# A change to a kernel

A Trainium2 kernel in raw Bass. Each change is traced through the code before it is run; then its result is given, and at the end why.

## The inputs

From the reference program:

~~~python
kernel_name = 'mk_sandwich_d2_jaxref_r4_1eff1b'
~~~

The reference program's inputs, by name, type and shape:

~~~text
L0_attn_x: float32 [8, 1024, 256]
L0_attn_Wq1: float32 [256, 256]
L0_attn_Wq2: float32 [256, 256]
L0_attn_Wk1: float32 [256, 256]
L0_attn_Wk2: float32 [256, 256]
L0_attn_Wv: float32 [256, 512]
L0_attn_Wo: float32 [512, 256]
L0_attn_lq1: float32 [16, 16]
L0_attn_lk1: float32 [16, 16]
L0_attn_lq2: float32 [16, 16]
L0_attn_lk2: float32 [16, 16]
L0_ffn_W1: float32 [1024, 256]
L0_ffn_b1: float32 [1024]
L0_ffn_W2: float32 [256, 1024]
L0_ffn_b2: float32 [256]
L1_attn_W1: float32 [256, 512]
L1_attn_b1: float32 [512]
L1_attn_W2: float32 [256, 256]
L1_attn_b2: float32 [256]
L1_attn_conv_shared_weight: float32 [16, 15]
L1_ffn_gate_w: float32 [16, 256]
L1_ffn_gate_b: float32 [16]
L1_ffn_We1: float32 [16, 256, 128]
L1_ffn_be1: float32 [16, 128]
L1_ffn_We2: float32 [16, 128, 256]
L1_ffn_be2: float32 [16, 256]
L1_ffn_We3: float32 [16, 256, 128]
L1_ffn_be3: float32 [16, 128]
L1_ffn_ws1: float32 [256, 256]
L1_ffn_bs1: float32 [256]
L1_ffn_ws2: float32 [256, 256]
L1_ffn_bs2: float32 [256]
L1_ffn_ws3: float32 [256, 256]
L1_ffn_bs3: float32 [256]
~~~

## The kernel

This version passes the check below. Parts that the changes do not touch are left out, as marked.

~~~python
import math
from contextlib import ExitStack
import concourse.bass as bass
from concourse import mybir
F32, BF16, U32, F32R = mybir.dt.float32, mybir.dt.bfloat16, mybir.dt.uint32, mybir.dt.float32r
ALU, ACT, AX = mybir.AluOpType, mybir.ActivationFunctionType, mybir.AxisListType
P = 128
B, S, E = 8, 1024, 256
H, D = 16, 16
VD = 2 * D
VC = VD
VO = VD + 1
EC = E // P
GT = 4
GN = GT * P
G = B * S // GN
GB = S // GN
SB = S // P
MATS = 4
# ... lines 20 to 23 left out
NE, NG, INTER, NSH = 16, 4, 128, 2
NX = NE + NSH
EPG = NE // NG
TT = 2 * P
EPS = 1e-5
LAM_INIT = 0.8 - 0.6 * math.exp(-0.3 * (12 - 1))
MASKED = -1e30
BIG = 1e30
class Chain:
    def __init__(self, eng, sem, per_turn=0):
        self.eng, self.sem, self.per, self.base, self.n = eng, sem, per_turn, 0, 0
    def turn(self, g):
        assert self.n in (0, self.per), (self.n, self.per)
        self.base, self.n = g * self.per, 0
    def mark(self, ins):
        ins.then_inc(self.sem, 1)
        self.n += 1
    def wait(self):
        self.eng.wait_ge(self.sem, self.base + self.n)
    def link(self, ins):
        self.mark(ins)
        self.wait()
# ... lines 46 to 69 left out
class Mem:
    def __init__(self, nc, ctx, tag):
        self.nc, self.ctx, self.tag, self.own = nc, ctx, tag, []
    def sb(self, name, shape, dt=F32):
        return self.ctx.enter_context(self.nc.sbuf_tensor(f"{self.tag}_{name}", shape, dt))
    def ps(self, name, shape=(P, 512)):
        return self.ctx.enter_context(self.nc.psum_tensor(f"{self.tag}_{name}", list(shape), F32))
    def sem(self, name):
        self.own.append(self.nc.semaphore(f"{self.tag}_{name}").__enter__())
        return self.own[-1]
# ... lines 80 to 96 left out
def bcast(ap, shape):
    return ap.to_broadcast(shape)
# ... lines 99 to 220 left out
def project(nc, I, C, x_in, parts, values):
# ... lines 222 to 224 left out
    with ExitStack() as ctx:
# ... lines 226 to 229 left out
        stats, mv, var, rstd = m.sb("stats", [P, GT, 6]), m.sb("mv", [P, GT, 2]), m.sb("var", [P, GT]), m.sb("rstd", [P, GT])
# ... lines 231 to 233 left out
        TQ = 4
# ... lines 235 to 237 left out
        tp = [m.ps(f"tp{i}") for i in range(2)]
# ... lines 239 to 268 left out
        def _(pool):
# ... lines 270 to 272 left out
                nc.gpsimd.tensor_tensor(rstd[:], var[:], C["neghalf"][:, 0:GT], ALU.pow).then_inc(rstd_ready, 1)
            def ternary(n, q):
                w, exact = (C[k][:].rearrange("p c n -> p (c n)")[:, q * TW:(q + 1) * TW] for k in (("w1t", "w1r"), ("w2t", "w2r"))[n])
                done = Chain(pool, tern_steps)
# ... lines 277 to 365 left out
        def _(pe):
            def transposes(g):
                pe.wait_ge(xn_ready, g + 1)
                if g:
                    pe.wait_ge(xl_ready, g * EC)
                for c in range(EC):
                    for t in range(GT):
                        ins = nc.tensor.transpose(tp[c][:, t * P:(t + 1) * P], xn[:, t, c * P:(c + 1) * P], C["ident"][:])
                    ins.then_inc(tp_ready, 1)
# ... lines 375 to 401 left out
def attend(nc, I, C, parts, values, heads):
    PARTS6 = [(0, 0), (0, 1), (1, 0), (1, 1), (0, 2), (2, 0)]
    KR = len(PARTS6) * D
    SL = 4
    T = B * H // 2
    HB = GN // P
# ... lines 408 to 413 stand in the diff
    NST = NGR * len(BLOCKS)
    DIAG = [g for g, (half, j, off) in enumerate(GROUPS) if j >= HB * half]
    SUMS = [HB * 2, NGR]
    ITEMS = [(a, mp, i, c) for a in range(2) for mp in range(2) for k in range(HB)
             for i, c in ((HB + k, 0), (k, 0), (HB + k, 1))]
    NI = len(ITEMS)
    NM = 4 * SB
    RING = [("max", n) for n in range(NI)]
    for before, step in ((35, ("turn", 0)), (6, ("rows", 0)), (4, ("turn", 1))):
        RING.insert(before, step)
    RING_AT = [20, 22, 22, 22, 24, 25, 25, 26, 28, 29, 30, 31, 33, 34, 34, 37, 37, 37, 39, 39, 40, 41, 42, 42, 46, 47,
# ... lines 425 to 441 stand in the diff
    with ExitStack() as ctx:
        m = Mem(nc, ctx, "att")
        ops = m.sb("ops", [KR + 3, SL, 2, MATS, S], BF16)
        va = m.sb("va", [P, SL, 2, SB, VC])
        pr = m.sb("p", [P, R, 4, GN])
        mcol = m.sb("mcol", [P, 2, 2, NM])
        mneg = m.sb("mneg", [NM, 2, P])
        mpart = m.sb("mpart", [NM, 3, P], BF16)
# ... lines 450 to 468 stand in the diff
        block = ctx.enter_context(nc.Block())
        @block.sync
# ... lines 471 to 476 stand in the diff
                sp.dma_start(va[:, s].rearrange("p a t v -> p a (t v)"), vd[t]).then_inc(loaded[s], 16)
            def place(t, s):
                sp.wait_ge(mp_ready, t + 1)
                for k in range(3):
                    for a in range(2):
# ... lines 482 to 496 stand in the diff
                    load(t + 3, (t + 3) % SL)
                if t + 1 < T:
                    place(t + 1, (t + 1) % SL)
# ... lines 500 to 509 stand in the diff
                a, mp, i, c = ITEMS[n]
                k, s = RING_NO["max", t, n], t % SL
                if k >= NB:
                    pe.wait_ge(ring_read, k - NB + 1)
                w, diag = min(GN, (i + 1) * P - c * GN), i // HB == c
                ins = nc.tensor.matmul(ring[k % NB][:, 0:w], ops[0:KR, s, a, mp, i * P:(i + 1) * P],
                                       ops[0:KR, s, a, 2 + mp, c * GN:c * GN + w], start=True, stop=not diag)
                if diag:
                    ins = nc.tensor.matmul(ring[k % NB][:, w - P:w], C["identb"][:], C["mask"][:], start=False, stop=True)
                ins.then_inc(ring_ready, 1)
            def max_rows(t):
                k = RING_NO["rows", t, 0]
                pe.wait_ge(max_joined, t + 1)
                pe.wait_ge(ring_read, k - NB + 1)
                nc.tensor.transpose(ring[k % NB][0:NM, 0:P], mcol[:, t % 2, 0], C["ident"][:]).then_inc(ring_ready, 1)
            def turn_sums(t, x):
                k = RING_NO["turn", t, x]
                pe.wait_ge(o_copied, 2 * t + x + 1)
                pe.wait_ge(ring_read, k - NB + 1)
                for b in range(HB):
                    ins = nc.tensor.transpose(ring[k % NB][:, b * P:(b + 1) * P], ot[:, x, b * P:(b + 1) * P], C["ident"][:])
                ins.then_inc(ring_ready, 1)
            def scores(t, n):
                (half, j, off), (a, mp), s = GROUPS[n // 4], BLOCKS[n % 4], t % SL
                if t * NST + n >= NS:
                    pe.wait_ge(exp_done, t * NST + n - NS + 1)
                nc.tensor.matmul(stp[(t * NST + n) % NS][:, off:GN], ops[:, s, a, 2 + mp, j * P:(j + 1) * P],
                                 ops[:, s, a, mp, half * GN + off:(half + 1) * GN], start=True, stop=True).then_inc(st_ready, 1)
            def pv(t, g):
                half, j, off = GROUPS[g]
                if j == 0 and (t or not half):
                    pe.wait_ge(o_copied, 2 * t + 1 - half)
                pe.wait_ge(exp_done, t * NST + 4 * g + 4)
                if g in DIAG:
                    pe.wait_ge(masked, t * len(DIAG) + DIAG.index(g) + 1)
                for b, (a, mp) in enumerate(BLOCKS):
                    row = b * VC
                    ins = nc.tensor.matmul(op[row:row + VC, off:GN], va[:, t % SL, a, j, :], pr[:, g % R, b, off:GN],
                                           start=(j == 0), stop=(j == HB * (half + 1) - 1), tile_position=(0, row))
                ins.then_inc(pv_done, 1)
            pe.wait_ge(loaded[0], LOADS)
# ... lines 551 to 566 stand in the diff
                            if PV_AT[g] == late * NST + n and 0 <= t - late < T:
# ... lines 568 to 574 stand in the diff
                                elif kind == "rows":
                                    max_rows(pair)
                                else:
                                    turn_sums(pair, x)
        @block.scalar
        def _(act):
            def copy_o(t, x):
                act.wait_ge(pv_done, t * NGR + SUMS[x])
# ... lines 583 to 588 stand in the diff
                    off = GROUPS[g][2]
                    if t < T:
                        if b == 0 and t * NGR + g >= R:
                            act.wait_ge(pv_done, t * NGR + g - R + 1)
                        act.wait_ge(st_ready, t * NST + n + 1)
                        act.activation(pr[:, g % R, b, off:GN], stp[(t * NST + n) % NS][:, off:GN], ACT.Exp, scale=SCALE).then_inc(exp_done, 1)
                    for x in range(2):
                        late, at_ = divmod(COPY_AT[x], NST)
                        if n == at_ and 0 <= t - late < T:
# ... lines 598 to 631 stand in the diff
                        d = pr[:, g % R, :, off:off + P]
                        pool.affine_select(out=d, in_=d, compare_op=ALU.is_ge, fill=0.0, base=0,
                                           pattern=[[0, 4], [1, P]], channel_multiplier=-1).then_inc(masked, 1)
        @block.vector
        def _(v):
            mc, nch = Chain(v, mp_steps, 3), Chain(v, norm_steps, 2)
            def reduce_item(t, n):
                a, mp, i, c = ITEMS[n]
                k, col = RING_NO["max", t, n], (2 * a + mp) * SB + i
                v.wait_ge(ring_ready, k + 1)
                v.tensor_reduce(mcol[:, t % 2, c, col:col + 1], ring[k % NB][:, 0:min(GN, (i + 1) * P - c * GN)],
                                AX.X, ALU.max).then_inc(ring_read, 1)
                if n == NI - 1:
                    join_chunks(t, k)
            def join_chunks(t, k):
                v.wait_ge(ring_read, k + 1)
                one, two = (mcol[:, t % 2, c].rearrange("p (h i) -> p h i", i=SB)[:, :, HB:SB] for c in range(2))
                v.tensor_tensor(one, one, two, ALU.max).then_inc(max_joined, 1)
            def max_parts(t):
# ... lines 651 to 655 left out
                v.tensor_scalar(mneg[:, 0], ring[k % NB][0:NM, 0:P], -1.0, None, ALU.mult).then_inc(ring_read, 1)
                v.wait_ge(ring_read, k + 1)
# ... lines 658 to 663 left out
            def norm(t, x):
# ... lines 665 to 667 left out
                if k >= 2:
                    v.wait_ge(joined, 2 * (k - 1))
                if k:
                    v.wait_ge(ring_read, RING_NO["turn", t - 1 + x, 1 - x] + 1)
                o = ring[no % NB][:].rearrange("p (b m w) -> p b m w", b=HB, m=4)
                nch.link(v.reciprocal(rl[:], o[:, :, :, VR]))
                lam = C["neglam"][:, 2 * t:2 * t + 2]
                nch.link(v.tensor_tensor(rl[:, :, 1:4:2], rl[:, :, 1:4:2], bcast(lam.unsqueeze(1), [P, HB, 2]), ALU.mult))
                v.tensor_tensor(o12[:, k % 2], o[:, :, :, 0:VR], bcast(rl[:].unsqueeze(3), [P, HB, 4, VR]), ALU.mult).then_inc(ring_read, 1)
# ... lines 677 to 685 stand in the diff
                        if kind == "max":
                            reduce_item(pair, x)
                        elif kind == "rows":
                            max_parts(pair)
                        else:
                            norm(pair, x)
class Power:
    def __init__(self, C, before):
        self.asked, self.told, self.C, self.before = C["var_ready"], C["rstd_ready"], C, before
    def request(self, ins):
        ins.then_inc(self.asked, 1)
    def receive(self, v, k):
        v.wait_ge(self.told, self.before + k + 1)
    def ask(self, v, ins, k):
        self.request(ins)
        self.receive(v, k)
    def serve(self, nc, pool, var, rstd, k):
# ... lines 703 to 711 stand in the diff
    order = [(g, c) for g in range(2) for c in range(HC)] + [(0, HC + c) for c in range(EC)]
    for g in range(G):
        order += [(g + 2, c) for c in range(HC) if g + 2 < G] + [(g + 1, HC + c) for c in range(EC) if g + 1 < G]
    before = {one: n for n, one in enumerate(order)}
    last = {}
    for n, (g, c) in enumerate(order):
        last[g, c] = max([k for k in range(n) if order[k][1] % 2 == c % 2], default=None)
    return order, before, last
def merge_and_ffn(nc, I, C, heads, x_in, x_out):
    HC = H * VD // P
# ... lines 722 to 732 stand in the diff
        yn, yb, yf, xo = m.sb("yn", [P, GT, E]), m.sb("yb", [P, GT, E]), m.sb("yf", [P, GT, E]), m.sb("xo", [P, 2, GT, E])
        stats, mv = m.sb("stats", [P, 3, GT, 6]), m.sb("mv", [P, 3, GT, 2])
# ... lines 735 to 750 stand in the diff
        block = ctx.enter_context(nc.Block())
# ... lines 752 to 758 stand in the diff
                sp.wait_ge(out_ready, g + 1)
                sp.dma_start(at(og, g), xo[:, g % 2]).then_inc(x_stored[g % 2], 16)
            for g in range(2):
# ... lines 762 to 774 stand in the diff
                if g + 4 < G:
                    sp.wait_ge(x1_ready, g + 3)
                    load_x(g + 4)
            store(G - 1)
            for r in range(2):
                sp.wait_ge(x_stored[r], 16 * G // 2)
# ... lines 781 to 791 stand in the diff
            def bank_free(g, c):
                was = last[g, c]
                if was is None:
                    return
                pe.wait_ge(tp_copied, was + 1)
                if chunks[was][1] >= HC:
# ... lines 798 to 807 stand in the diff
                if g and t % 2 == 0:
                    pe.wait_ge(ya_read, 4 * (g - 1) + 2 * (t // 2) + 2)
                for c in range(HC):
                    ins = nc.tensor.matmul(ya[t // 2][:, t % 2 * E:(t % 2 + 1) * E], mt[:, c, t * P:(t + 1) * P],
                                           C["wo"][:, c], start=(c == 0), stop=(c == HC - 1))
                ins.then_inc(ya_ready, 1)
            def turn_x(g):
                pe.wait_ge(xn_ready, g + 1)
                for c in range(EC):
                    bank_free(g, HC + c)
                    for t in range(GT):
                        ins = nc.tensor.transpose(tp[c % 2][:, t * P:(t + 1) * P], xn[:, g % 2, t, c * P:(c + 1) * P], C["ident"][:])
                    ins.then_inc(tp_ready, 1)
# ... lines 821 to 846 left out
            for g in range(G):
# ... lines 848 to 856 left out
                        turn_x(g + 1)
                for t in range(GT):
# ... lines 859 to 869 stand in the diff
            def x_group(g):
                for c in range(EC):
                    act.wait_ge(tp_ready, turned(g, HC + c))
                    act.activation(xt[:, g % 2, c].bitcast(F32R), tp[c % 2][:], ACT.Copy).then_inc(tp_copied, 1)
            def scaled(dst, src, n, t):
                return act.activation(dst, src, ACT.Identity, bias=nmr[:, n, t:t + 1], scale=rstd[:, n, t:t + 1])
            def norm_merged(g):
                act.wait_ge(ya_scale, g + 1)
                if g:
                    act.wait_ge(x1_ready, g)
                for t in range(GT):
                    scaled(yn[:, t], ya[t // 2][:, t % 2 * E:(t % 2 + 1) * E], 0, t).then_inc(ya_read, 1)
            def norm_x(g):
                act.wait_ge(x1_scale, g + 1)
                if g >= 2:
                    act.wait_ge(tp_ready, turned(g - 2, NTP - 1))
                for t in range(GT):
                    ins = scaled(xn[:, g % 2, t], x1[:, g % 3, t], 1, t)
                ins.then_inc(xn_ready, 1)
# ... lines 889 to 895 left out
            def gelu(g, n):
                act.wait_ge(hid_ready, g * FM + n + 1)
                if g:
# ... lines 899 to 916 stand in the diff
                    if ahead and n in (0, 2):
                        merged(g + 2, n)
                        merged(g + 2, n + 1)
                    gelu(g, n)
                    if n == 3 and g + 1 < G:
                        norm_x(g + 1)
                    if n == 4 and g:
# ... lines 924 to 952 stand in the diff
            def scales(n, k, ready):
                power.receive(v, k)
                v.scalar_tensor_tensor(out=nmr[:, n], in0=mv[:, n, :, 0], scalar=-1.0, in1=rstd[:, n], op0=ALU.mult, op1=ALU.mult).then_inc(ready, 1)
            def merged_stats(g):
                v.wait_ge(ya_ready, (g + 1) * GT)
                spread(0, lambda t: ya[t // 2][:, t % 2 * E:(t % 2 + 1) * E])
            def merged_add(g):
                v.wait_ge(ya_read, 4 * (g + 1))
# ... lines 961 to 963 left out
                v.tensor_tensor(x1[:, g % 3], xs[:, g % 2], yn[:], ALU.add).then_inc(x1_ready, 1)
                v.wait_ge(x1_ready, g + 1)
                spread(1, lambda t: x1[:, g % 3, t])
            def x_low(g):
                for c in range(EC):
                    v.wait_ge(tp_copied, turned(g, HC + c))
                    v.tensor_tensor(xl[:, g % 2, c].bitcast(F32R), tp[c % 2][:], xt[:, g % 2, c], ALU.subtract).then_inc(xl_ready, 1)
# ... lines 971 to 973 left out
            def finish_stats(g):
                if g:
                    v.wait_ge(yf_ready, g)
                for n in range(2):
                    v.wait_ge(yo_ready, g * GT + 2 * n + 2)
                    v.tensor_tensor(yb[:, 2 * n:2 * n + 2], yo[n][:].rearrange("p (t e) -> p t e", t=2),
                                    bcast(C["b2"][:].unsqueeze(1), [P, 2, E]), ALU.add).then_inc(yo_read, 1)
# ... lines 981 to 985 left out
                    v.wait_ge(x_stored[g % 2], 16 * (g // 2))
                v.tensor_tensor(xo[:, g % 2], x1[:, g % 3], yf[:], ALU.add).then_inc(out_ready, 1)
# ... lines 988 to 1015 stand in the diff
                    low_part(g, n)
                if g + 1 < G:
                    x_low(g + 1)
                low_part(g, 5)
                low_part(g, 6)
                if g:
                    finish(g - 1)
# ... lines 1023 to 1030 stand in the diff
            finish_stats(G - 1)
            scales(2, nth["c", G - 1], y_scale)
            finish(G - 1)
def convolve(nc, I, C, x_in, x_out):
# ... lines 1035 to 1040 left out
    with ExitStack() as ctx:
# ... lines 1042 to 1051 left out
        stats, mv, var, rstd = m.sb("stats", [P, SB, 6]), m.sb("mv", [P, SB, 2]), m.sb("var", [P, SB]), m.sb("rstd", [P, SB])
        tap, yo = [m.ps(f"tap{i}") for i in range(NTL)], [m.ps(f"yo{i}") for i in range(2)]
        ap, gpp = m.ps("a"), m.ps("g")
        tp = [ap, gpp]
        x_loaded, x_stored = m.sems("x_loaded", 2), m.sems("x_stored", 2)
        (edges, in_stats, tap_done, out_stats, xn_ready, tp_ready, tp_copied, a_ready, g_ready, sig_done, glu_done,
# ... lines 1058 to 1064 stand in the diff
        @block.sync
        def _(sp):
            def body(b, i, r, left):
# ... lines 1068 to 1077 left out
            for dst, src, sem in expert_weights(I, C):
                sp.dma_start(dst, src).then_inc(sem, 16)
            turns(sp, B, 2, body)
            for r in range(2):
                sp.wait_ge(x_stored[r], 16 * (B // 2 + 1))
# ... lines 1083 to 1091 left out
        def _(pe):
            pe.wait_ge(C["s_conv"], 64)
            pe.wait_ge(edges, 2 + EC * NT)
            def gates(b):
                pe.wait_ge(xn_ready, b + 1)
                wait_pos(pe, glu_done, b * NTL)
                wait_pos(pe, sig_done, b * NTL)
                for n, (c, h) in enumerate(TILES):
                    wait_pos(pe, tp_copied, b * NTL + n - 1)
                    for t in range(GT):
                        ins = nc.tensor.transpose(tp[n % 2][:, t * P:(t + 1) * P], xn[:, h * GT + t, c * P:(c + 1) * P], C["ident"][:])
                    ins.then_inc(tp_ready, 1)
                pe.wait_ge(tp_copied, (b + 1) * NTL)
# ... lines 1105 to 1156 left out
                    v.tensor_scalar(dg[:, c, k], C["ident"][:], C["filt"][:, c, k:k + 1], None, ALU.mult).then_inc(edges, 1)
# ... lines 1158 to 1230 left out
def experts(nc, I, C, x_in, x_out):
    NT2 = (2 * B * S + NE * (TT - 1)) // TT
    REG = B * S + TT
    DUMP = NE * REG
    LEAST = 2 * B * S // TT
    NDUMP = NT2 - LEAST
    SPARE = DUMP - LEAST * TT
    TQ = TT // P
    XB = 4
    RW = E + XB
    XN, YB = 4, 3
    W3, W2, BE2, BI = 2 * INTER, 4 * INTER, 4 * INTER + E, 4 * INTER + 2 * E
    rows = nc.dram_tensor("moe_rows", (DUMP + NDUMP * TT, RW), F32, kind="Internal").ap()
    outs = nc.dram_tensor("moe_outs", (2 * B * S + XB * TT, E), F32, kind="Internal").ap()
    with ExitStack() as ctx:
        m = Mem(nc, ctx, "moe")
        sh = m.sb("sh", [P, G, GT, E])
        work = m.sb("work", [P, 2 * GT * E + XN * 2 * GT * RW + 2 * EC * GN + 4 * GN])
# ... lines 1249 to 1261 left out
        yo, sg, hg = second.take("r t e", r=XB, t=TQ, e=E), second.take("r n", r=2, n=TT), second.take("r n", r=2, n=TT)
# ... lines 1263 to 1268 left out
        stats, mv, var, rstd = m.sb("stats", [P, GT, 6]), m.sb("mv", [P, GT, 2]), m.sb("var", [P, GT]), m.sb("rstd", [P, 2, GT])
# ... lines 1270 to 1278 left out
        pos, base = m.sb("pos", [P, GT, NE]), m.sb("base", [P, NE])
# ... lines 1280 to 1283 left out
        steps, tile_no = m.sb("steps", [P, B * S // TT]), m.sb("tile_no", [P, 1])
# ... lines 1285 to 1291 left out
        tp, rt, ct, h1, h3 = bank[0:2], bank[2], bank[3], bank[4:6], bank[6:8]
# ... lines 1293 to 1296 left out
        (consts, own_steps, scale_ready, xn_ready, tp_ready, xt_ready, lg_ready, lg_shift, exp_done, weighed, sel_ready, cum_ready, slots_ready,
         h1_ready, h3_ready, silu_done, h_done, y_ready, sh_ready, zeros_stored, tab_ready, tabt_ready, rows_ready, w13_ready,
         xgt_ready, tx_ready, hx_ready, sx_done, gx_done, yx_ready, yo_ready, ids_set, ids_ready, yn_ready, out_ready) = (m.sem(n) for n in (
            "consts", "own_steps", "scale_ready", "xn_ready", "tp_ready", "xt_ready", "lg_ready", "lg_shift", "exp_done", "weighed", "sel_ready",
            "cum_ready", "slots_ready", "h1_ready", "h3_ready", "silu_done", "h_done", "y_ready", "sh_ready", "zeros_stored",
            "tab_ready", "tabt_ready", "rows_ready", "w13_ready", "xgt_ready", "tx_ready", "hx_ready", "sx_done", "gx_done",
            "yx_ready", "yo_ready", "ids_set", "ids_ready", "yn_ready", "out_ready"))
        power = Power(C, 4 * G + 2 * B)
        xw, sw = C["xw"], C["sw"]
        NC = 13
        xg_in = x_in.rearrange("(g t p) e -> g p t e", p=P, t=GT)
        yin = outs[0:2 * B * S].rearrange("(g t p k) e -> g p t k e", p=P, t=GT, k=2)
        og = x_out.rearrange("(g t p) e -> g p t e", p=P, t=GT)
        block = ctx.enter_context(nc.Block())
        @block.sync
        def _(sp):
# ... lines 1313 to 1323 left out
            for n in range(NDUMP):
                sp.dma_start(rows[DUMP + n * TT:DUMP + (n + 1) * TT].rearrange("(p t) e -> p (t e)", t=TQ), zero[:].rearrange("p t e -> p (t e)")).then_inc(zeros_stored, 16)
            for g in range(G - 2):
                sp.wait_ge(xn_ready, 2 * g + 2)
# ... lines 1328 to 1353 left out
        def _(pool):
            pool.memset(zero[:, :, 0:E], 0.0).then_inc(consts, 1)
            pool.iota(zero[:, :, E:RW], [[1, TQ], [TT, XB]], base=2 * B * S, channel_multiplier=TQ, allow_small_or_imprecise_dtypes=True).then_inc(consts, 1)
# ... lines 1357 to 1359 left out
            pool.iota(rev[:], [[-1, NE]], base=NE, channel_multiplier=0, allow_small_or_imprecise_dtypes=True).then_inc(consts, 1)
# ... lines 1361 to 1411 left out
        def _(pe):
# ... lines 1413 to 1419 left out
                        ins = nc.tensor.transpose(tp[c][:, t * P:(t + 1) * P], xn[:, g % XN, 0, t, c * P:(c + 1) * P], C["ident"][:])
# ... lines 1421 to 1472 left out
                ins = nc.tensor.matmul(tp[0][0:1, n * P:n * P + NT2], tab[0:NT2, n:n + 1], C["ident"][0:NT2, 0:NT2], start=True, stop=True)
# ... lines 1474 to 1476 left out
            def turn(i):
# ... lines 1478 to 1482 left out
                        ins = nc.tensor.transpose(tx[i % 2][:, c * TT + t * P:c * TT + (t + 1) * P], xg[:, i % XB, t, c * P:(c + 1) * P], C["ident"][:])
# ... lines 1484 to 1516 left out
        def _(act):
# ... lines 1518 to 1528 left out
            def normal(g):
# ... lines 1530 to 1532 left out
                for k in range(2):
                    for t in range(GT):
                        ins = act.activation(xn[:, g % XN, k, t, 0:E], xs[:, g % 2, t], ACT.Identity, bias=nmr[:, g % 2, t:t + 1],
                                             scale=rstd[:, g % 2, t:t + 1])
# ... lines 1537 to 1588 left out
        def _(v):
# ... lines 1590 to 1658 left out
            def keep(g):
# ... lines 1660 to 1719 left out
            def biased(i, one):
# ... lines 1721 to 1723 left out
                v.tensor_tensor(yo[:, i % XB], yx[i % 2][:].rearrange("p (t e) -> p t e", t=TQ),
                                bcast(part_of(one, BE2, BE2 + E).unsqueeze(1), [P, TQ, E]), ALU.add).then_inc(yo_ready, 1)
# ... lines 1726 to 1762 left out
def program(nc, I, out):
    with ExitStack() as ctx:
        m = Mem(nc, ctx, "c")
        C = {
            "filt": m.sb("filt", [P, EC, K]), "neglam": m.sb("neglam", [P, B * H]),
            "ident": m.sb("ident", [P, P]), "fold": m.sb("fold", [P, 2 * VO]),
            "thr": m.sb("thr", [P, 2, 2]), "identb": m.sb("identb", [P, P], BF16), "mask": m.sb("mask", [P, P], BF16),
            "tri_g": m.sb("tri_g", [P, NG, NG]), "neghalf": m.sb("neghalf", [P, H * GT]),
            "s_qkv": m.sem("s_qkv"), "s_ffn": m.sem("s_ffn"), "s_conv": m.sem("s_conv"), "s_moe": m.sem("s_moe"), "go": m.sem("go"),
            "var_ready": m.sem("var_ready"), "rstd_ready": m.sem("rstd_ready"),
            "sw": m.sb("sw", [P, NSH, 2 * EC * INTER + E]),
            "xb1": m.sb("xb1", [P, NX]), "xb3": m.sb("xb3", [P, NX]), "bs2": m.sb("bs2", [P, E]),
            "gw": m.sb("gw", [P, EC, NE]), "gb": m.sb("gb", [P, GT, NE]),
# ... lines 1776 to 1782 stand in the diff
            ffn = Mem(nc, until_ffn, "f")
            C["wo"], C["b1"], C["b2"] = ffn.sb("wo", [P, H * VD // P, E]), ffn.sb("b1", [P, FM]), ffn.sb("b2", [P, E])
# ... lines 1785 to 1836 left out
~~~

## The check

Each version is built for the chip and then run in the instruction-level simulator with its race detector on. The run must end, and the outputs must be finite and agree with the reference within bounds. A version can fail by a data race, a semaphore race, a deadlock, NaN or inf, wrong values, a read of memory that it has not written, or a refusal by the build. The simulator fills memory that was never written with NaN and refuses most reads of bytes that still belong to an earlier tile.

## Change 1, to the kernel above

~~~diff
--- before.py
+++ after.py
@@ -408,6 +408,7 @@
     SCALE = 1.0 / math.sqrt(D)
     VR = VC - 1
     R, NB, NS = 6, 4, 3
+    FIRST_BY_SP = 3
     GROUPS = [(half, j, max(0, j - HB * half) * P) for half in (1, 0) for j in range(HB * (half + 1))]
     NGR = len(GROUPS)
     BLOCKS = [(a, mp) for a in range(2) for mp in range(2)]
@@ -425,17 +426,16 @@
                47, 47, 48, 49, 49, 50, 51, 52, 53, 53, 54, 55, 55, 57, 59, 60, 60, 60, 61, 61, 64, 65, 65, 67, 67]
     PV_AT = [10, 10, 15, 21, 27, 27, 35, 35, 38, 44, 48, 48]
     COPY_AT = [35, 48]
-    JOIN_BEFORE = {0: 0, 2: 1}
+    SCALE_AT = 2
     def ring_step(t, k):
         kind, n = RING[k]
         pair = {"max": t + 2, "rows": t + 1, "turn": t - n}[kind]
-        return (kind, pair, n) if 0 <= pair < T else None
+        return (kind, pair, n) if 0 <= pair < T and (kind, t) != ("rows", -1) else None
     RING_NO = {}
     for n in range(NI):
         RING_NO["max", 0, n] = n
-        RING_NO["max", 1, n] = NI + 1 + n
     RING_NO["rows", 0, 0] = NI
-    for t in range(T + 1):
+    for t in range(-1, T + 1):
         for k in range(len(RING)):
             if ring_step(t, k):
                 RING_NO.setdefault(ring_step(t, k), len(RING_NO))
@@ -450,19 +450,21 @@
         ot = m.sb("ot", [P, 2, GN])
         rl = m.sb("rl", [P, HB, 4])
         o12 = m.sb("o12", [P, 2, HB, 4, VR])
-        ofin = m.sb("ofin", [P, 2, 2, SB, VD])
-        osum = m.sb("osum", [P, 2, HB, VC // 2])
+        ofin = m.sb("ofin", [P, 2, SB, 2, VD])
+        od = m.sb("od", [P, 2, 2, HB, VD])
+        osum = m.sb("osum", [P, 2, 2, HB, VC // 2])
+        orms = m.sb("orms", [P, 2, HB])
         ring = [m.ps(f"ring{i}") for i in range(NB)]
         stp = [m.ps(f"st{i}") for i in range(NS)]
         op = m.ps("pv")
         loaded, max_placed, o_stored = m.sems("loaded", SL), m.sems("max_placed", SL), m.sems("o_stored", 2)
         (ones_set, ring_ready, ring_read, max_joined, mp_steps, mp_ready, st_ready, exp_done, masked, pv_done, o_copied,
-         norm_steps, joined, summed, negated, head_ready) = (m.sem(n) for n in (
+         norm_steps, joined, summed, scaled, head_ready) = (m.sem(n) for n in (
              "ones_set", "ring_ready", "ring_read", "max_joined", "mp_steps", "mp_ready", "st_ready", "exp_done", "masked",
-             "pv_done", "o_copied", "norm_steps", "joined", "summed", "negated", "head_ready"))
+             "pv_done", "o_copied", "norm_steps", "joined", "summed", "scaled", "head_ready"))
         pd = parts.rearrange("k m (t a d) n -> t k d a m n", d=D, a=2)
         vd = values.rearrange("(t a) p n -> t p a n", a=2)
-        hd = heads.rearrange("(t a) p n -> t p a n", a=2)
+        hd = heads.rearrange("(b c) p (s h n) -> b h p c s n", c=GB, s=GT, h=H // 2)
         LOADS = 16 * (2 * len(PARTS6) * 2 + 1)
         PLACED = 16 * 6
         ctx.callback(cleared, nc, m)
@@ -471,6 +473,8 @@
         def _(sp):
             def load(t, s):
                 for n, (a, b) in enumerate(PARTS6):
+                    if t == 0 and n >= FIRST_BY_SP:
+                        continue
                     for side, part in ((0, a), (2, b)):
                         for mat in range(side, side + 2):
                             sp.dma_start(ops[n * D:(n + 1) * D, s, :, mat, :], pd[t, part, :, :, mat]).then_inc(loaded[s], 16)
@@ -482,15 +486,16 @@
                         sp.dma_start(ops[KR + k:KR + k + 1, s, a, 0:2, :], mpart[a * NM // 2:(a + 1) * NM // 2, k, :]).then_inc(max_placed[s], 16)
             def store(t, q):
                 sp.wait_ge(head_ready, 2 * (t + 1))
-                sp.dma_start(hd[t], ofin[:, q].rearrange("p a b v -> p a (b v)")).then_inc(o_stored[q], 16)
+                for c in range(GB):
+                    sp.dma_start(hd[t // (H // 2), t % (H // 2), :, c], ofin[:, q, c * GT:(c + 1) * GT].rearrange("p s a v -> p s (a v)")).then_inc(o_stored[q], 16)
             later = later_weights(I, C)
             for t in range(3):
                 load(t, t)
             sp.wait_ge(ones_set, 1)
             place(0, 0)
             for t in range(T):
-                if t >= 2:
-                    store(t - 2, t % 2)
+                if t >= 3:
+                    store(t - 3, (t - 3) % 2)
                 if t + 3 < T:
                     if t:
                         sp.wait_ge(pv_done, t * NGR)
@@ -500,10 +505,10 @@
                 if t < SL:
                     for dst, src, sem in later[t::SL]:
                         sp.dma_start(dst, src).then_inc(sem, 16)
-            for t in (T - 2, T - 1):
+            for t in (T - 3, T - 2, T - 1):
                 store(t, t % 2)
             for r in range(2):
-                sp.wait_ge(o_stored[r], 16 * (T // 2))
+                sp.wait_ge(o_stored[r], 16 * GB * (T // 2))
         @block.tensor
         def _(pe):
             def max_item(t, n):
@@ -551,16 +556,13 @@
             for n in range(NI):
                 max_item(0, n)
             max_rows(0)
-            pe.wait_ge(loaded[1], LOADS)
-            for n in range(NI):
-                max_item(1, n)
-            for t in range(T + 1):
-                if t < T:
+            for t in range(-1, T + 1):
+                if 0 <= t < T:
                     pe.wait_ge(max_placed[t % SL], PLACED * (t // SL + 1))
                 if t + 2 < T:
                     pe.wait_ge(loaded[(t + 2) % SL], LOADS * ((t + 2) // SL + 1))
                 for n in range(NST):
-                    if t < T:
+                    if 0 <= t < T:
                         scores(t, n)
                     for late in (1, 0):
                         for g in range(NGR):
@@ -568,7 +570,7 @@
                                 pv(t - late, g)
                     for late in (1, 0):
                         for k in range(len(RING)):
-                            if RING_AT[k] == late * NST + n and t >= late and ring_step(t - late, k):
+                            if RING_AT[k] == late * NST + n and t >= late - 1 and ring_step(t - late, k):
                                 kind, pair, x = ring_step(t - late, k)
                                 if kind == "max":
                                     max_item(pair, x)
@@ -583,6 +585,10 @@
                 if t:
                     act.wait_ge(ring_read, RING_NO["turn", t - 1, x] + 1)
                 act.activation(ot[:, x], op[:], ACT.Copy).then_inc(o_copied, 1)
+            for n in range(FIRST_BY_SP, len(PARTS6)):
+                for side in (0, 2):
+                    for mat in range(side, side + 2):
+                        act.dma_start(ops[n * D:(n + 1) * D, 0, :, mat, :], pd[0, PARTS6[n][side // 2], :, :, mat]).then_inc(loaded[0], 16)
             for t in range(T + 1):
                 for n in range(NST):
                     g, b = n // 4, n % 4
@@ -598,34 +604,45 @@
                             copy_o(t - late, x)
         @block.gpsimd
         def _(pool):
-            def join(t, x):
+            done = Chain(pool, summed)
+            steps = Chain(pool, scaled)
+            def add_up(t, x):
+                k = 2 * t + x
+                pool.wait_ge(ring_read, RING_NO["turn", t, x] + 1)
+                both = o12[:, k % 2].rearrange("p b (a m) w -> p a b m w", a=2)
+                for a in range(2):
+                    pool.tensor_tensor(od[:, 0, a, :, 0:VR], both[:, a, :, 0], both[:, a, :, 1], ALU.add).then_inc(joined, 1)
+                pool.wait_ge(joined, 2 * k + 2)
+                done.link(pool.tensor_tensor(od[:, 1, :, :, 0:VR], od[:, 0, :, :, 0:VR], od[:, 0, :, :, 0:VR], ALU.mult))
+                done.mark(pool.tensor_copy(osum[:, :, :, :, VR // 2:], od[:, :, :, :, VR // 2:VR // 2 + 1]))
+                done.link(pool.tensor_tensor(osum[:, :, :, :, 0:VR // 2], od[:, :, :, :, 0:VR // 2], od[:, :, :, :, VR // 2 + 1:VR], ALU.add))
+                for w in (8, 4, 2, 1):
+                    done.link(pool.tensor_tensor(osum[:, :, :, :, 0:w], osum[:, :, :, :, 0:w], osum[:, :, :, :, w:2 * w], ALU.add))
+            def scale(t, x):
                 k, q, half = 2 * t + x, t % 2, 1 - x
-                pool.wait_ge(ring_read, RING_NO["turn", t, x] + 1)
                 if t >= 2:
-                    pool.wait_ge(o_stored[q], 16 * (t // 2))
-                both = o12[:, k % 2].rearrange("p b (a m) w -> p a b m w", a=2)
-                here = ofin[:, q, :, half * HB:(half + 1) * HB]
-                for a in range(2):
-                    pool.tensor_tensor(here[:, a, :, 0:VR], both[:, a, :, 0], both[:, a, :, 1], ALU.add).then_inc(joined, 1)
-                pool.wait_ge(joined, 2 * k + 2)
-                if k:
-                    pool.wait_ge(head_ready, k)
-                more = Chain(pool, summed)
-                more.base = 5 * k
-                pool.tensor_copy(osum[:, :, :, VR // 2:], here[:, :, :, VR // 2:VR // 2 + 1]).then_inc(summed, 1)
-                more.n += 1
-                more.link(pool.tensor_tensor(osum[:, :, :, 0:VR // 2], here[:, :, :, 0:VR // 2], here[:, :, :, VR // 2 + 1:VR], ALU.add))
-                for w in (8, 4, 2):
-                    more.link(pool.tensor_tensor(osum[:, :, :, 0:w], osum[:, :, :, 0:w], osum[:, :, :, w:2 * w], ALU.add))
-                pool.tensor_scalar(osum[:, :, :, 0:2], osum[:, :, :, 0:2], -1.0, None, ALU.mult).then_inc(negated, 1)
-                pool.wait_ge(negated, k + 1)
-                pool.tensor_tensor(here[:, :, :, VR:], osum[:, :, :, 0:1], osum[:, :, :, 1:2], ALU.add).then_inc(head_ready, 1)
+                    pool.wait_ge(o_stored[q], 16 * GB * (t // 2))
+                total, square = osum[:, 0, :, :, 0], osum[:, 1, :, :, 0]
+                keep = 1.0 / (1.0 - LAM_INIT) ** 2
+                steps.mark(pool.tensor_scalar(od[:, 0, :, :, VR], total, -1.0, None, ALU.mult))
+                steps.link(pool.tensor_tensor(orms[:], total, total, ALU.mult))
+                steps.link(pool.tensor_tensor(orms[:], orms[:], square, ALU.add))
+                steps.link(pool.tensor_scalar(orms[:], orms[:], keep / VD, keep * EPS, ALU.mult, ALU.add))
+                steps.link(pool.tensor_tensor(orms[:], orms[:], C["neghalf"][:, 0:2 * HB].rearrange("p (a b) -> p a b", a=2), ALU.pow))
+                pool.tensor_tensor(ofin[:, q, half * HB:(half + 1) * HB].rearrange("p b a v -> p a b v"), od[:, 0], bcast(orms[:].unsqueeze(3), [P, 2, HB, VD]),
+                                   ALU.mult).then_inc(head_ready, 1)
+                pool.wait_ge(head_ready, k + 1)
             pool.memset(ops[KR:KR + 3, :, :, 2:4, :].rearrange("p s a m n -> p (s a) (m n)"), 1.0).then_inc(ones_set, 1)
             pool.wait_ge(ones_set, 1)
-            for t in range(T + 1):
+            for t in range(T + 2):
                 for n, g in enumerate(DIAG):
-                    if t and n in JOIN_BEFORE:
-                        join(t - 1, JOIN_BEFORE[n])
+                    if n == 0 and t >= 2:
+                        add_up(t - 2, 1)
+                        scale(t - 2, 1)
+                    if n == 0 and 1 <= t <= T:
+                        add_up(t - 1, 0)
+                    if n == SCALE_AT and 1 <= t <= T:
+                        scale(t - 1, 0)
                     if t < T:
                         off = GROUPS[g][2]
                         pool.wait_ge(exp_done, t * NST + 4 * g + 4)
@@ -677,9 +694,7 @@
             for n in range(NI):
                 reduce_item(0, n)
             max_parts(0)
-            for n in range(NI):
-                reduce_item(1, n)
-            for t in range(T + 1):
+            for t in range(-1, T + 1):
                 for k in range(len(RING)):
                     if ring_step(t, k):
                         kind, pair, x = ring_step(t, k)
@@ -703,9 +718,9 @@
         pool.wait_ge(self.asked, self.before + k + 1)
         nc.gpsimd.tensor_tensor(rstd, var, self.C["neghalf"][:, 0:var.shape[1]], ALU.pow).then_inc(self.told, 1)
 def power_order():
-    order = ["h", "h", "a", "b", "h", "a", "b"]
+    order = ["a", "b", "a", "b"]
     for g in range(G):
-        order += ["c"] * (g > 0) + ["h"] * (g + 3 < G) + ["a", "b"] * (g + 2 < G)
+        order += ["c"] * (g > 0) + ["a", "b"] * (g + 2 < G)
     return order + ["c"]
 def turn_order():
     HC = H * VD // P
@@ -722,11 +737,9 @@
     NTP = HC + EC
     with ExitStack() as ctx:
         m = Mem(nc, ctx, "ffn")
-        os_ = m.sb("os", [P, 2, H, GT, VD])
+        os_ = m.sb("os", [P, 2, GT, H * VD])
         xs = m.sb("xs", [P, 2, GT, E])
-        sq = m.sb("sq", [P, H * GT, VD])
-        hv, hr = m.sb("hv", [P, H * GT]), m.sb("hr", [P, H * GT])
-        on, mt = m.sb("on", [P, GT, H * VD]), m.sb("mt", [P, HC, GN])
+        mt = m.sb("mt", [P, HC, GN])
         x1, xn = m.sb("x1", [P, 3, GT, E]), m.sb("xn", [P, 2, GT, E])
         xt, xl = m.sb("xt", [P, 2, EC, GN]), m.sb("xl", [P, 2, EC, GN])
         hf, ht, hl = m.sb("hf", [P, FM, GN]), m.sb("ht", [P, FM, GN]), m.sb("hl", [P, FM, GN])
@@ -735,16 +748,15 @@
         var, rstd, nmr = m.sb("var", [P, 3, GT]), m.sb("rstd", [P, 3, GT]), m.sb("nmr", [P, 3, GT])
         tp, hp, ya, yo = ([m.ps(f"{n}{i}") for i in range(2)] for n in ("tp", "hp", "ya", "yo"))
         h_loaded, x_loaded, x_stored = m.sems("h_loaded", 2), m.sems("x_loaded", 2), m.sems("x_stored", 2)
-        (own_steps, squared, summed, on_ready, tp_ready, tp_copied, ya_ready, ya_scale, ya_read, x1_ready, x1_scale, xn_ready,
+        (own_steps, tp_ready, tp_copied, ya_ready, ya_scale, ya_read, x1_ready, x1_scale, xn_ready,
          xl_ready, hid_ready, gelu_done, lo_ready, yo_ready, yo_read, y_scale, yf_ready, out_ready) = (m.sem(n) for n in (
-            "own_steps", "squared", "summed", "on_ready", "tp_ready", "tp_copied", "ya_ready", "ya_scale", "ya_read", "x1_ready", "x1_scale",
+            "own_steps", "tp_ready", "tp_copied", "ya_ready", "ya_scale", "ya_read", "x1_ready", "x1_scale",
             "xn_ready", "xl_ready", "hid_ready", "gelu_done", "lo_ready", "yo_ready", "yo_read", "y_scale", "yf_ready", "out_ready"))
         power = Power(C, 0)
         chunks, before, last = turn_order()
         def turned(g, c):
             return before[g, c] + 1
         w1r, w2r = C["w1r"], C["w2r"]
-        hg = heads.rearrange("(b h) p (c w) -> b c p h w", b=B, c=GB)
         xg = x_in.rearrange("(g t p) e -> g p t e", p=P, t=GT)
         og = x_out.rearrange("(g t p) e -> g p t e", p=P, t=GT)
         ctx.callback(cleared, nc, m)
@@ -752,7 +764,7 @@
         @block.sync
         def _(sp):
             def load_heads(g):
-                sp.dma_start(os_[:, g % 2].rearrange("p h t v -> p h (t v)"), hg[g // GB, g % GB]).then_inc(h_loaded[g % 2], 16)
+                sp.dma_start(os_[:, g % 2].rearrange("p t n -> p (t n)"), heads[g]).then_inc(h_loaded[g % 2], 16)
             def load_x(g):
                 sp.dma_start(xs[:, g % 2], at(xg, g)).then_inc(x_loaded[g % 2], 16)
             def store(g):
@@ -762,13 +774,13 @@
                 load_heads(g)
                 load_x(g)
             for g in range(2, 4):
-                sp.wait_ge(on_ready, g - 1)
+                sp.wait_ge(tp_ready, turned(g - 2, HC - 1))
                 load_heads(g)
                 sp.wait_ge(x1_ready, g - 1)
                 load_x(g)
             for g in range(G):
                 if g + 4 < G:
-                    sp.wait_ge(on_ready, g + 3)
+                    sp.wait_ge(tp_ready, turned(g + 2, HC - 1))
                     load_heads(g + 4)
                 if g:
                     store(g - 1)
@@ -781,11 +793,8 @@
         @block.gpsimd
         def _(pool):
             for k, work in enumerate(power_order()):
-                if work == "h":
-                    power.serve(nc, pool, hv[:], hr[:], k)
-                else:
-                    n = "abc".index(work)
-                    power.serve(nc, pool, var[:, n], rstd[:, n], k)
+                n = "abc".index(work)
+                power.serve(nc, pool, var[:, n], rstd[:, n], k)
         @block.tensor
         def _(pe):
             pe.wait_ge(C["s_ffn"], 48)
@@ -798,10 +807,10 @@
                     pe.wait_ge(xl_ready, chunks[was][0] * EC + chunks[was][1] - HC + 1)
             def turn_heads(g, c):
                 if c == 0:
-                    pe.wait_ge(on_ready, g + 1)
+                    pe.wait_ge(h_loaded[g % 2], 16 * (g // 2 + 1))
                 bank_free(g, c)
                 for t in range(GT):
-                    ins = nc.tensor.transpose(tp[c % 2][:, t * P:(t + 1) * P], on[:, t, c * P:(c + 1) * P], C["ident"][:])
+                    ins = nc.tensor.transpose(tp[c % 2][:, t * P:(t + 1) * P], os_[:, g % 2, t, c * P:(c + 1) * P], C["ident"][:])
                 ins.then_inc(tp_ready, 1)
             def merge(g, t):
                 pe.wait_ge(tp_copied, turned(g, HC - 1))
@@ -859,11 +868,6 @@
                     down(g, t)
         @block.scalar
         def _(act):
-            def square(g):
-                act.wait_ge(h_loaded[g % 2], 16 * (g // 2 + 1))
-                if g:
-                    act.wait_ge(summed, g)
-                act.activation(sq[:], os_[:, g % 2].rearrange("p h t v -> p (h t) v"), ACT.Square).then_inc(squared, 1)
             def merged(g, c):
                 act.wait_ge(tp_ready, turned(g, c))
                 act.activation(mt[:, c], tp[c % 2][:], ACT.Copy).then_inc(tp_copied, 1)
@@ -899,18 +903,14 @@
                     act.wait_ge(lo_ready, (g - 1) * FM + n + 1)
                 act.activation(hf[:, n], hp[n % 2][:], ACT.Gelu, bias=C["b1"][:, n:n + 1])
                 act.activation(ht[:, n].bitcast(F32R), hp[n % 2][:], ACT.Gelu, bias=C["b1"][:, n:n + 1]).then_inc(gelu_done, 1)
-            square(0)
             for c in range(HC):
                 merged(0, c)
-            square(1)
+            for c in range(HC):
+                merged(1, c)
             norm_merged(0)
             norm_x(0)
-            for c in range(HC):
-                merged(1, c)
-            square(2)
+            x_group(0)
             norm_merged(1)
-            x_group(0)
-            square(3)
             for g in range(G):
                 ahead = g + 2 < G
                 for n in range(FM):
@@ -924,29 +924,12 @@
                         norm_out(g - 1)
                     if n == 4 and g + 1 < G:
                         x_group(g + 1)
-                if g + 4 < G:
-                    square(g + 4)
                 if ahead:
                     norm_merged(g + 2)
             norm_out(G - 1)
         @block.vector
         def _(v):
             own = Chain(v, own_steps)
-            def head_sum(g):
-                v.wait_ge(squared, g + 1)
-                v.tensor_reduce(hv[:], sq[:], AX.X, ALU.add).then_inc(summed, 1)
-                v.wait_ge(summed, g + 1)
-                power.request(v.tensor_scalar(hv[:], hv[:], 1.0 / VD, EPS, ALU.mult, ALU.add))
-            def head_norm(g, k):
-                power.receive(v, k)
-                own.link(v.tensor_scalar(hr[:], hr[:], 1.0 - LAM_INIT, None, ALU.mult))
-                if g:
-                    v.wait_ge(tp_ready, turned(g - 1, HC - 1))
-                dst = on[:].rearrange("p t (h v) -> p h t v", h=H)
-                hrv = hr[:].rearrange("p (h t) -> p h t", h=H)
-                for t in range(GT):
-                    ins = v.tensor_tensor(dst[:, :, t], os_[:, g % 2, :, t], bcast(hrv[:, :, t:t + 1], [P, H, VD]), ALU.mult)
-                ins.then_inc(on_ready, 1)
             def spread(n, src):
                 mean_var(v, own, C["go"], src, stats[:, n], mv[:, n], GT)
                 power.request(v.tensor_scalar(var[:, n], mv[:, n, :, 1], EPS, None, ALU.add))
@@ -988,28 +971,20 @@
             nth = {}
             for k, work in enumerate(power_order()):
                 nth[work, power_order()[:k].count(work)] = k
-            head_sum(0)
-            head_norm(0, nth["h", 0])
-            head_sum(1)
             merged_stats(0)
-            head_norm(1, nth["h", 1])
             scales(0, nth["a", 0], ya_scale)
             merged_add(0)
             scales(1, nth["b", 0], x1_scale)
-            head_sum(2)
             merged_stats(1)
-            head_norm(2, nth["h", 2])
             scales(0, nth["a", 1], ya_scale)
+            x_low(0)
             merged_add(1)
-            x_low(0)
             for g in range(G):
                 ahead = g + 2 < G
                 if g + 1 < G:
                     scales(1, nth["b", g + 1], x1_scale)
                 if g:
                     finish_stats(g - 1)
-                if g + 3 < G:
-                    head_sum(g + 3)
                 if g:
                     scales(2, nth["c", g - 1], y_scale)
                 for n in range(5):
@@ -1023,8 +998,6 @@
                 low_part(g, 7)
                 if ahead:
                     merged_stats(g + 2)
-                if g + 3 < G:
-                    head_norm(g + 3, nth["h", g + 3])
                 if ahead:
                     scales(0, nth["a", g + 2], ya_scale)
                     merged_add(g + 2)
@@ -1058,7 +1031,7 @@
          taps_ready, taps_read, acc_ready, yo_ready, yo_read, out_ready) = (m.sem(n) for n in (
              "edges", "in_stats", "tap_done", "out_stats", "xn_ready", "tp_ready", "tp_copied", "a_ready", "g_ready", "sig_done",
              "glu_done", "taps_ready", "taps_read", "acc_ready", "yo_ready", "yo_read", "out_ready"))
-        power = Power(C, 4 * G)
+        power = Power(C, 3 * G)
         xg = x_in.rearrange("(b t p) e -> b p t e", p=P, t=SB)
         og = x_out.rearrange("(b t p) e -> b p t e", p=P, t=SB)
         block = ctx.enter_context(nc.Block())
@@ -1776,7 +1749,7 @@
         }
         parts = nc.dram_tensor("parts", (3, MATS, B * E, S), BF16, kind="Internal").ap()
         values = nc.dram_tensor("values", (B * H, P, SB * VC), F32, kind="Internal").ap()
-        heads = nc.dram_tensor("heads", (B * H, P, SB * VD), F32, kind="Internal").ap()
+        heads = nc.dram_tensor("heads", (B * GB, P, GT * H * VD), F32, kind="Internal").ap()
         x2 = nc.dram_tensor("x2", (B * S, E), F32, kind="Internal").ap()
         x3 = nc.dram_tensor("x3", (B * S, E), F32, kind="Internal").ap()
         with ExitStack() as until_ffn:
~~~

### Trace

**Step 1. Hunks in order.**
- attend constants: `FIRST_BY_SP = 3`; `SCALE_AT` replaces `JOIN_BEFORE`; `RING_NO` is numbered from t = -1.
- attend buffers: `ofin` is relaid, `od` and `orms` are added, `osum` doubles, `negated` becomes `scaled`, `hd` gets a new layout.
- SP: part of load 0 is skipped, `store` issues GB DMAs, stores run three pairs late.
- PE and Vector: loops from -1 replace the second prologue.
- ACT: issues the skipped loads.
- Pool: `join` becomes `add_up` and `scale`, with a loop to T+1.
- `power_order`: the "h" entries go.
- merge_and_ffn: `os_` is [P,2,GT,H*VD]; `sq`, `hv`, `hr`, `on`, `square`, `head_sum`, `head_norm` go; SP and PE waits move to `tp_ready` and `h_loaded`; ACT and Vector prologues are reordered.
- convolve: `Power(C, 3 * G)`.
- program: `heads` becomes (B*GB, P, GT*H*VD).

**Step 2. Loads of pair 0.** Does `loaded[0]` still reach LOADS? LOADS = 16*(2*6*2+1) = 400. SP issues 3*4 parts plus one `va` load, 13 DMAs; ACT issues 12. 25*16 = 400, and `pe.wait_ge(loaded[0], LOADS)` is the full count, so mixing two queues is harmless. load(4) reuses slot 0 only after `pv_done` ≥ NGR.

**Step 3. Ring numbering.** NST = 48, RING has 51 entries: turn 1 at index 4, rows at 7, turn 0 at 37. At t = -1, "max" gives pair 1, "rows" is excluded and "turn" is negative, so the 48 items follow `max_rows(0)` as numbers 49 to 96. PE at t = -1 runs late 0 only (`t >= late - 1`); at t = 0 late 1 gives ring_step(-1), the rest of pair 1. Vector walks the same order. Rows of pair 1 come in step 0, after every max of pair 1. At T, turn 1 of pair T-1 has RING_AT[4] = 24, late 0, so it is reached.

**Step 4. Pool order in attend.** Iteration 1: add_up(0,0), scale(0,0). Iteration 2: add_up(0,1), scale(0,1), add_up(1,0), scale(1,0). Iteration T+1: add_up(T-1,1), scale(T-1,1). So k runs 0, 1, 2, ... and `joined` reaches 2k+2 in order. Vector's `v.wait_ge(joined, 2 * (k - 1))` protects `o12[k % 2]`. Could this cycle? norm(t+1,1) at ring step t+2 needs add_up(t,1), at the head of Pool iteration t+2, whose `ring_read` comes from step t+1. No cycle.

**Step 5. Pool arithmetic and hazards.** VR = 31. `osum[15:]` takes element 15, `osum[0:15]` takes 0..14 plus 16..30, and folds 8, 4, 2, 1 finish the sum. Each dependent step is a `link`; the two `mark`s are covered by the following link. `scale` forms total² + square over VD = 32 elements, times keep, to the power -0.5, which is (1-LAM_INIT)/rms. `neghalf` has 64 columns and 8 are used. `pool.wait_ge(head_ready, k + 1)` precedes the next write of `od`. All operands are in SBUF, which Pool may access. The five-axis `osum` operands have uniform outer strides (256, 128, 32 in `od`), so they describe at most four free dims.

**Step 6. Stores.** T = 64, GB = 2. Is `ofin[q]` rewritten too early? scale(2,0) waits `o_stored[0]` ≥ 32, which is both DMAs of store(0), issued by SP at t = 3 once `head_ready` ≥ 2 (Pool iteration 2). SP reaches t = 3 after place(3), whose rows come in ring step 2, before Pool needs it. store(2) cannot be in flight during that wait, since it needs `head_ready` 6. The final wait is 16*2*32 = 1024. The DRAM indices b = t//8, h = t%8, row (s h n), n = 64, match `heads[g]` read as (t n) with columns (h v).

**Step 7. merge_and_ffn power sequence.** Vector requests a0, b0, a1, b1, then c, a, b per group, which is `power_order`. The count is 3 per group, 3G = 48 with G = 16. Before it was 4G = 64.

**Step 8. `mt` in the ACT prologue.** `merged(1, c)` now follows `merged(0, c)` with only `tp_ready`; formerly `norm_merged(0)` stood between, ordering it after merge(0) through `ya_scale`. Does PE issue merge(0) before turn_heads(1)? If so, matmuls complete in program order (the Trainium skill, TensorE page) and `tp_ready` covers it. The PE prologue is left out, so this remains possible but unshown.

**Step 9. `os_` reuse.** SP waits `turned(g-2, HC-1)` before load_heads(g). PE's transposes are the only readers left, and they end in order. The `h_loaded` count 16*(g//2+1) has one DMA in flight per slot. This is covered.

**Step 10. Later users of `var_ready` and `rstd_ready`.** Both semaphores live in C and count through the phases. convolve follows with `Power(C, 3 * G)`, before = 48, and by the passing offsets makes 2*B = 16 requests, ending at 64. The experts phase has the printed line `power = Power(C, 4 * G + 2 * B)`, and no hunk touches it. Its before is 80, where 64 is reached.

**Step 11. Following that value.** `serve` does `pool.wait_ge(self.asked, self.before + k + 1)`, so Pool waits for `var_ready` ≥ 81 at k = 0. Vector's first request in experts takes it to 65, then `receive` waits `rstd_ready` ≥ 81 while it stands at 64. Could requests run ahead and fill the gap? That would take 17 requests before the first receive. The phase has G = 16 groups with two `rstd` slots (`rstd` is [P, 2, GT]), so 17 requests ahead of the first receive are not likely. Could a clear between phases rescue it? The convolve offset, and 4G+2B in the passing version, show that the counts carry on. Pool and Vector therefore wait on each other; `rstd` for group 0 is never made, ACT's `normal(0)` never runs, and the phase cannot end. The request and serve calls in experts are in left-out lines, but the object is created there and `rstd` has no other printed producer.

**Step 12. Weighing.** The attend rewrite holds in every check. The `mt` overwrite is the only candidate race and depends on unseen PE order; it would come earlier if real. The stale experts offset holds on every schedule: a wait for 81 that can reach 65 before the first receive. The forecast is a hang in the experts phase.

Verdict before the run: it deadlocks (chance of passing: 3 in 100).

### Result

The version deadlocked.

~~~text
DeadlockException: Deadlock detected!
simulate(): machine quiescent with 34 timeline(s) still parked — deadlock:
  core 0 I-53610: parked on SemWait { wait: SyncWait { sync_type: semaphore, id: 237, ant_name: Some("moe_xn_ready"), wait_mode: sem_ge_imm, wait_value: Some(2), wait_reg: None }, receive_overhead_ns: 0 }
  core 0 I-55211: parked on SemWait { wait: SyncWait { sync_type: semaphore, id: 105, ant_name: Some("c_var_ready"), wait_mode: sem_ge_imm, wait_value: Some(81), wait_reg: None }, receive_overhead_ns: 35 }
  core 0 I-56604: parked on SemWait { wait: SyncWait { sync_type: semaphore, id: 237, ant_name: Some("moe_xn_ready"), wait_mode: sem_ge_imm, wait_value: Some(1), wait_reg: None }, receive_overhead_ns: 12 }
  core 0 I-60197: parked on SemWait { wait: SyncWait { sync_type: semaphore, id: 236, ant_name: Some("moe_scale_ready"), wait_mode: sem_ge_imm, wait_value: Some(1), wait_reg: None }, receive_overhead_ns: 8 }
[cut]
~~~

## Trying a fix

Steps 10 and 11 found this fault. The message shows `c_var_ready` awaited at 81, which is 4 * 16 + 2 * 8 + 0 + 1 from `power = Power(C, 4 * G + 2 * B)`, while change 1 leaves only 3 * 16 + 2 * 8 = 64 earlier requests. The waits on `moe_scale_ready` and `moe_xn_ready` follow from it.

~~~diff
--- before.py
+++ after.py
@@ -1275,5 +1275,5 @@
             "tab_ready", "tabt_ready", "rows_ready", "w13_ready", "xgt_ready", "tx_ready", "hx_ready", "sx_done", "gx_done",
             "yx_ready", "yo_ready", "ids_set", "ids_ready", "yn_ready", "out_ready"))
-        power = Power(C, 4 * G + 2 * B)
+        power = Power(C, 3 * G + 2 * B)
         xw, sw = C["xw"], C["sw"]
         NC = 13
~~~

With offset 64 the first wait in experts is for 65, which Vector's first request reaches, and `receive` waits for the matching `rstd_ready`. No buffer or other count changes. The remaining risk is the reordered ACT prologue, where `merged(1, c)` rewrites `mt` on the strength of PE order in left-out lines; the run reached experts without a reported race. Values have not yet been compared, so the relaid `heads` could still be wrong, though its indices agree. Chance of passing: 88 in 100.

The patched version passed the check.

The run confirms that offset 64 lets the phases finish with values in bounds; it was not made on a chip. The patch cures the fault, adds no order and gives up no overlap or part of the change. The printed code shows no other offset to mend. That convolve makes 2 * B requests, that Vector's first request in experts reaches 65 and that the `moe_` waits follow rests on left-out lines, likely as read. No hunk was tested alone.

## Why change 1 failed

The rule comes from the code: `var_ready` and `rstd_ready` live in `C` and count across phases, so each phase's `Power` offset must equal the requests made before it. Before the change, the 16 "h" requests made merge_and_ffn's total 4G = 64, and the old offset was right. A chip would hang too (not run): the Trainium skill's page on debugging hangs lists unsatisfiable semaphore waits among the usual causes.

The trace in hindsight. The forecast of the trace was right, and for the real cause: steps 10 and 11 decided it. Step 8 rested on the left-out PE prologue and left a possible race on `mt`; the patched version keeps that ACT order and passed with the race detector on. Step 11 rested partly on left-out request and serve calls in experts, and bounded them by the 17 requests needed; the message and the passing run settle that. The other attend and merge changes stand in the patched version, which passed with them together, so none is proven alone.

To carry over. When a change adds or removes requests on a semaphore that counts across phases, recompute the starting offset of every later phase, including those in functions the diff does not touch.
